# A change to a kernel

A Trainium2 kernel in raw Bass. Each change is traced through the code before it is run; then its result is given, and at the end why.

## The inputs

The reference program's inputs, by name, type and shape:

~~~text
L0_attn_hidden_states: float32 [1, 2048, 1024]
L0_attn_wq: float32 [1024, 1024]
L0_attn_bq: float32 [1024]
L0_attn_wk: float32 [1024, 1024]
L0_attn_bk: float32 [1024]
L0_attn_wv: float32 [1024, 1024]
L0_attn_bv: float32 [1024]
L0_attn_wl: float32 [1024, 1024]
L0_attn_bl: float32 [1024]
L0_ffn_w1: float32 [2752, 1024]
L0_ffn_w2: float32 [2752, 1024]
L0_ffn_w3: float32 [1024, 2752]
~~~

## The kernel

This version passes the check below. Parts that the changes do not touch are left out, as marked.

~~~python
from contextlib import ExitStack
import numpy as np
import concourse.bass as bass
from concourse import mybir
F32 = mybir.dt.float32
F16 = mybir.dt.float16
I32 = mybir.dt.int32
I8 = mybir.dt.int8
ALU = mybir.AluOpType
ACT = mybir.ActivationFunctionType
AX = mybir.AxisListType
ALL_MAX = bass.bass_isa.ReduceOp.max
P = 128
QUAD = 32
BANK = 512
# ... lines 16 to 25 left out
LEVELS = len(NF4) - 1
BOUNDS = (NF4[:-1] + NF4[1:]) * np.float32(0.5)
def strict_compare(bound):
# ... lines 29 to 31 left out
    for k in range(2000):
# ... lines 33 to 35 left out
        if best is None or off < best[0]:
# ... lines 37 to 42 left out
SIGN_RING = 5
class Count:
# ... lines 45 to 51 left out
    def wait(self, eng):
        eng.wait_ge(self.sem, self.base + self.off)
def layer(nc, x, wq, bq, wk, bk, wv, bv, w1, w2, w3, out):
    TOK, E = x.shape[-2:]
    FF = w1.shape[0]
    HD = QUAD
    HEADS = E // HD
    C = E // P
    T = TOK // P
    SB = TOK // BANK
    FT = FF // P
    REST = FF - FT * P
    NB = E // BLOCK
    HALVES = E // BANK
    GROUP = 2
    UNITS = 3 * (FT + 1)
    x_dram = x.rearrange("a s e -> (a s) e")
    x1_dram = nc.dram_tensor("x1", [TOK, E], F32).ap()
    x2_hi_dram = nc.dram_tensor("x2_hi_dram", [TOK, E], F16).ap()
    x2_lo_dram = nc.dram_tensor("x2_lo_dram", [TOK, E], F16).ap()
    with ExitStack() as whole:
        def sem(name):
            return whole.enter_context(nc.semaphore(name))
        def keep(name, shape, dt=F32):
            return whole.enter_context(nc.sbuf_tensor(name, shape, dt))
        bank = whole.enter_context(nc.psum_tensor("bank", [P, 8, BANK], F32))
# ... lines 78 to 80 left out
        absmax = keep("absmax", [P, FT + 1, 3, NB])
# ... lines 82 to 98 left out
        def both(attend_program, feed_program, eng):
            feed = feed_program(eng)
            attend_program(eng, feed)
# ... lines 102 to 119 left out
def attention(nc, g):
    C, T, E, NB, FT, REST, HEADS, HD, HALVES = (g[k] for k in "C T E NB FT REST HEADS HD HALVES".split())
    bank, ident, sem = g["bank"], g["ident"], g["sem"]
# ... lines 123 to 126 left out
    x_dram, x1_dram, x2_hi_dram, x2_lo_dram = (g[k] for k in "x_dram x1_dram x2_hi_dram x2_lo_dram".split())
    w_qkv = [g["wq"], g["wk"], g["wv"]]
    b_qkv = [g["bq"], g["bk"], g["bv"]]
    w1, w2, w3 = g["w1"], g["w2"], g["w3"]
    seq = Count(dve_seq)
# ... lines 132 to 139 stand in the diff
        with nc.sbuf_tensor("w_raw0", [P, C, E], F32) as w_raw0:
            pass
        bias = sb("bias", [P, 3, E])
        x_nat = sb("x_nat", [P, 2, E])
        x_res = sb("x_res", [P, E])
        xT_hi = sb("xT_hi", [P, 2, C, P], F16)
        xT_lo = sb("xT_lo", [P, 2, C, P], F16)
# ... lines 147 to 172 left out
        def moments(dve, rows, part, mv, ve, ready):
            for h in range(2):
                last = nc.vector.bn_stats(part[:, h], rows[:, h * BANK:(h + 1) * BANK])
# ... lines 176 to 191 left out
        def turn(rows, done):
            for h in range(2):
                for c in range(4 * h, 4 * h + 4):
                    last = nc.tensor.transpose(bank[:, TURN + h, (c % 4) * P:(c % 4 + 1) * P], rows[:, c * P:(c + 1) * P], ident[:])
                last.then_inc(done, 1)
        def split_hi(act, n, hi, turned, hi_done):
            for h in range(2):
                act.wait_ge(turned, 2 * n + h + 1)
                nc.scalar.activation(hi[:, 4 * h:4 * h + 4].rearrange("p c s -> p (c s)"), bank[:, TURN + h],
                                     ACT.Copy, scale=X_SCALE).then_inc(hi_done, 1)
        def split_lo(dve, n, lo, hi, hi_done, lo_done):
            for h in range(2):
                dve.wait_ge(hi_done, 2 * n + h + 1)
                nc.vector.scalar_tensor_tensor(lo[:, 4 * h:4 * h + 4].rearrange("p c s -> p (c s)"), bank[:, TURN + h], X_SCALE,
                                               hi[:, 4 * h:4 * h + 4].rearrange("p c s -> p (c s)"),
                                               ALU.mult, ALU.subtract).then_inc(lo_done, 1)
        RING = 4
        FILLS = C * 2
        PART = C // LOADS
# ... lines 211 to 213 left out
        with (nc.sbuf_tensor("w_raw1", [P, C, E], F32) as w_raw1, nc.sbuf_tensor("w_raw2", [P, C, E], F32) as w_raw2,
              nc.sbuf_tensor("part_max", [P, 3, LOADS], F32) as part_max,
              nc.sbuf_tensor("lo_abs", [P, E], F16) as lo_abs, nc.Block() as block):
            w_raw = [w_raw0, w_raw1, w_raw2]
            @block.sync
            def _(sp):
                for m in range(3):
                    rows = w_qkv[m].rearrange("(t p) d -> p t d", p=P)
                    for k in range(LOADS):
                        part = slice(k * PART, (k + 1) * PART)
# ... lines 224 to 227 left out
                for m in range(3):
                    sp.dma_start(bias[:, m], b_qkv[m].rearrange("(o n) -> o n", o=1).to_broadcast([P, E])).then_inc(bias_in, 16)
# ... lines 230 to 248 left out
            def _(dve):
# ... lines 250 to 256 left out
                def find_scale(m):
                    col = slice(m, m + 1)
# ... lines 259 to 268 left out
                for k in range(LOADS):
                    look(0, k)
                find_scale(0)
                for m in range(3):
                    dve.wait_ge(scale_set, m + 1)
# ... lines 274 to 280 stand in the diff
                        if m < 2 and f in LOOKS:
                            look(m + 1, LOOKS[f])
                        elif m < 2 and f == SCALE:
                            find_scale(m + 1)
                        elif m == 2 and f == STATS:
# ... lines 286 to 288 left out
                split_lo(dve, 0, xT_lo[:, 0], xT_hi[:, 0], x_hi_done, x_lo_done)
                dve.wait_ge(lo_looked, 3 * C)
                nc.vector.tensor_reduce(lo_sum[:, 0:1], lo_sums[:], AX.X, ALU.max).then_inc(lo_sum_ready, 1)
            @block.scalar
            def _(act):
                def look_at_lo(q):
# ... lines 295 to 301 stand in the diff
                    for f in range(FILLS):
# ... lines 303 to 309 stand in the diff
                split_hi(act, 0, xT_hi[:, 0], x_turned, x_hi_done)
                look_at_lo(3 * C - 1)
            @block.tensor
            def _(pe):
                pe.wait_ge(consts_set, 5 + LEVELS)
                for m in range(3):
                    for k in range(LOADS):
                        pe.wait_ge(w_in[m][k], 16)
                    for f in range(FILLS):
                        n = m * FILLS + f
                        c, half = f // 2, f % 2
                        if n >= RING:
                            pe.wait_ge(w_lo_done, n - RING + 1)
                        for j in range(BANK // P):
                            t = half * (BANK // P) + j
                            last = nc.tensor.transpose(bank[:, n % RING, j * P:(j + 1) * P],
# ... lines 326 to 329 left out
        x2_hi = sb("x2_hi", [P, C, P], F16)
        x2_lo = sb("x2_lo", [P, C, P], F16)
        qkv = sb("qkv", [P, 3, E])
# ... lines 333 to 338 left out
        flipped = sb("flipped", [P, E])
        ff_raw = sb("ff_raw", [P, E])
# ... lines 341 to 345 left out
        projected = sem("projected")
# ... lines 347 to 369 left out
        absmax_done = sem("absmax_done")
        PROJ_RING = 4
        mixing = bank[:, 4:6].rearrange("p b n -> p (b n)")
        scores = mixing.rearrange("p (t h) -> p t h", h=HEADS)
        context = mixing.rearrange("p (t d) -> p t d", d=HD)
        quadrants = [slice(a * QUAD, (a + 1) * QUAD) for a in range(P // QUAD)]
        LOOP = (T - 4) // 2
# ... lines 377 to 404 stand in the diff
                sp.wait_ge(absmax_done, j + 1)
                if m == 2:
                    sp.sem_inc(held, 1)
                if m < 2:
                    sp.dma_start(ff_raw[0:rows], (w1, w2)[m][bass.ds(first, rows), :]).then_inc(ff_in, 16)
                else:
                    sp.dma_start(ff_raw[:, 0:C * rows].rearrange("p (t h) -> p t h", t=C),
# ... lines 412 to 418 stand in the diff
                if normalize and not (it is None and n + 2 >= T):
                    sp.wait_ge(x_turned, 2 * n + 2)
                    load_x(sp, n + 2, u)
                for look in todo[:1]:
                    load_ff(*look)
# ... lines 424 to 429 stand in the diff
                    sp.wait_ge(x2_turned, 2 * (n - 1))
                    load_res(sp, n - 1)
                for look in todo[4:]:
                    load_ff(*look)
                if end:
                    sp.wait_ge(x2_lo_done, 2 * n)
# ... lines 436 to 442 stand in the diff
            sp.wait_ge(x1_out, 16 * T)
            sp.wait_ge(x2_out, 32 * (T + 1))
        def gpsimd(pool, feed):
            def step(n, u, it, project=True, normalize=True, attend=True, end=True, feed=None):
                if normalize:
                    inv_std(pool, n + 1)
                if end:
                    pool.wait_ge(ctx_ready, n - 1)
                    pool.wait_ge(res_in, 16 * (n - 1))
                    nc.gpsimd.tensor_tensor(x_res[:], x_res[:], flipped[:], ALU.add).then_inc(res_done, 1)
                    pool.wait_ge(var2_ready, n - 1)
                    nc.gpsimd.tensor_tensor(rstd2[:], var_eps2[:], power[:, 0:1], ALU.pow).then_inc(rstd2_ready, 1)
                if feed and attend:
                    next(feed)
# ... lines 457 to 463 stand in the diff
                i = 2 * m + h
                cols = slice(h * BANK, (h + 1) * BANK)
                dve.wait_ge(projected, 6 * n + i + 1)
                nc.vector.scalar_tensor_tensor(qkv[:, m, cols], bank[:, (6 * u + i) % PROJ_RING], un_scale[:, m:m + 1],
                                               bias[:, m, cols], ALU.mult, ALU.add).then_inc(evacuated, 1)
            def look_at(tile, m, j, rows):
                dve.wait_ge(ff_in, 16 * (j + 1))
                if m < 2:
                    part, blocks = slice(0, rows), NB
                else:
                    part, blocks = slice(0, P), C * rows // BLOCK
# ... lines 475 to 478 left out
                nc.vector.tensor_reduce(to, ff_raw[part, 0:blocks * BLOCK].rearrange("p (b e) -> p b e", e=BLOCK),
                                        AX.X, ALU.max, apply_absolute_value=True).then_inc(absmax_done, 1)
            def step(n, u, it, project=True, normalize=True, attend=True, end=True, feed=None):
                todo = looks(n, u, it)
# ... lines 483 to 485 left out
                if it is not None:
                    seq.at(before_loop + it * (2 * MARKS) + u * MARKS)
# ... lines 488 to 495 left out
                if attend:
# ... lines 497 to 499 left out
                                        qkv[:, 2].rearrange("p (h d) -> p d h", d=HD)).then_inc(v_ready, 1)
                if normalize:
                    norm_apply(dve, n + 1, 1 - u)
                look()
# ... lines 504 to 518 stand in the diff
                    seq.wait(dve)
                    nc.vector.tensor_tensor(probs[:], scores, row_max[:].unsqueeze(2).to_broadcast([P, QUAD, HEADS]),
                                            ALU.subtract).then_inc(centered, 1)
                    if feed:
                        next(feed)
# ... lines 524 to 528 left out
                if feed:
                    next(feed)
                if attend:
                    dve.wait_ge(exp_done, n)
                    if end:
                        dve.wait_ge(res_done, n - 1)
                    nc.vector.transpose(flipped[:].rearrange("p (t h) -> p t h", h=HEADS), probs[:]).then_inc(p_ready, 1)
                if normalize:
                    split_lo(dve, n + 1, xT_lo[:, 1 - u], xT_hi[:, 1 - u], x_hi_done, x_lo_done)
                if attend:
# ... lines 539 to 545 stand in the diff
                    if not (it is None and n == 0):
# ... lines 547 to 552 stand in the diff
                look()
                if project:
                    evacuate(n, u, 1, 1)
                    dve.wait_ge(evacuated, 6 * n + 4)
                    nc.vector.transpose(kT[:].rearrange("p t h -> p h t"),
# ... lines 558 to 568 stand in the diff
                    assert seq.off == MARKS
                    if u == 1:
                        seq.at(before_loop + LOOP * 2 * MARKS)
            before_loop = 3 * 4 + 2 * 2 + 2 + 5
            dve.sem_inc(absmax_done, 1)
# ... lines 574 to 577 left out
            dve.wait_ge(bias_in, 48)
            all_steps(dve, step, feed)
        def scalar(act, feed):
            def place(diag, compact, done):
                for rows in quadrants:
# ... lines 583 to 595 stand in the diff
                if attend:
                    act.wait_ge(p_ready, n)
# ... lines 598 to 603 stand in the diff
                if project:
                    act.wait_ge(q_ready, n + 1)
# ... lines 606 to 611 stand in the diff
            def project_one(n, u, it, m, with_lo, between=None):
                for h in range(2):
                    i = 2 * m + h
                    to = bank[:, (6 * u + i) % PROJ_RING]
                    cols = slice(h * BANK, (h + 1) * BANK)
                    if not (it is None and n == 0 and i < PROJ_RING):
# ... lines 618 to 627 stand in the diff
                        ins = nc.tensor.matmul(to, x, w, start=j == 0, stop=j == len(passes) - 1)
                        if j == len(passes) - 1:
                            ins.then_inc(projected, 1)
                        slot = h * len(passes) + j - skip
                        if between and slot >= 0:
                            between(slot * QUAD // slots, (slot + 1) * QUAD // slots)
            def step(n, u, it, project=True, normalize=True, attend=True, end=True, feed=None,
# ... lines 635 to 653 left out
                if project:
                    pe.wait_ge(x_lo_done, 2 * n + 2)
                    project_one(n, u, it, 0, with_lo, score if attend else None)
                elif attend:
                    score(0, QUAD)
                if normalize:
# ... lines 660 to 663 left out
                if project:
                    project_one(n, u, it, 1, with_lo)
                if end:
                    pe.wait_ge(normed2, n - 1)
                    if normalize:
                        pe.wait_ge(x_lo_done, 2 * (n + 2))
                    else:
                        pe.wait_ge(x2_lo_done, 2 * (n - 1))
                    turn(x_res[:], x2_turned)
                if project:
# ... lines 674 to 693 stand in the diff
    C, T, E, NB, FT, REST, SB, HALVES, GROUP, UNITS = (g[k] for k in "C T E NB FT REST SB HALVES GROUP UNITS".split())
    bank, ident, sem = g["bank"], g["ident"], g["sem"]
    absmax, compare_bias, power = (g[k] for k in "absmax compare_bias power".split())
    top, top_all, pow2, inv_pow2, w_scale, un_scale = (g[k] for k in "top top_all pow2 inv_pow2 w_scale un_scale".split())
    x1_dram, x2_hi_dram, x2_lo_dram, out = (g[k] for k in "x1_dram x2_hi_dram x2_lo_dram out".split())
# ... lines 699 to 701 left out
    ROUNDS = (FT + 1) // GROUP
    ST_BLOCK = BANK // P
    UNIT = ((0, 0), (1, 0), (0, 1), (1, 1), (2, 0), (2, 1), (0, 2), (1, 2), (0, 3))
    AHEAD = 3
    WINDOWS = 6
    STEP_STARTS = (0, 16, 32, 48, 64, 77, 6 * LEVELS)
    with ExitStack() as mine:
# ... lines 709 to 724 stand in the diff
        acc = sb("acc", [P, T, E])
        spare = codes[:, 1]
        squares = spare[:, 0:(FT + 1) * 2 * NB].rearrange("p (t m b) -> p t m b", m=2, b=NB)
        norms = spare[:, (FT + 1) * 2 * NB:][:, 0:(FT + 1) * 2].rearrange("p (t m) -> p t m", m=2)
        norm_prod = spare[:, (FT + 1) * 2 * (NB + 1):][:, 0:FT + 1]
# ... lines 730 to 758 left out
        def down_bank(st, h):
            return bank[:, (GATE, UP)[h]] if st % 2 == 0 else bank[:, DOWN + h]
        def rows_of(m, size):
            return (size, E) if m < 2 else (P, C * size)
        def per_block(table, r, v, size):
            m, ahead = UNIT[v]
            rows, cols = rows_of(m, size)
# ... lines 766 to 769 left out
            return part.unsqueeze(2).to_broadcast([rows, cols // BLOCK, BLOCK])
        def rounds(eng, body):
            with eng.Fori(0, ROUNDS - 2) as r:
                body(r, FULL)
            body(ROUNDS - 2, (P, P, P, REST))
            body(ROUNDS - 1, (P, REST, 0, 0))
# ... lines 776 to 780 left out
        FULL = (P, P, P, P)
        first_units = [[(v, k) for k in range(LEVELS)] for v in range(AHEAD)]
        def portion(steps, i, n):
            return steps[i * len(steps) // n:(i + 1) * len(steps) // n]
        def ring(v, k):
            return (LEVELS * v + k) % SIGN_RING
        def split_parts(w12T, w3T, m, par, h, size):
            if m == 1 and size < P:
                return (w12T[:, par, 0, 4 * h:4 * h + 4, size:2 * size],
                        bank[:, TURN + h].rearrange("p (c s) -> p c s", s=P)[:, :, 0:size])
            if m < 2:
                return (w12T[:, par, m, 4 * h:4 * h + 4, 0:size],
                        bank[:, TURN + h].rearrange("p (c s) -> p c s", s=P)[:, :, 0:size])
            return w3T[0:size, par, h * BANK:(h + 1) * BANK], bank[0:size, TURN + h]
        def sync(sp):
            def load(r, v, size):
                m, ahead = UNIT[v]
                rows, cols = rows_of(m, size)
# ... lines 799 to 804 left out
                if m < 2:
                    sp.dma_start(w_nat[0:rows, slot], (w1, w2)[m][bass.ds(first, rows), :]).then_inc(w_in[slot], 16)
                else:
                    sp.dma_start(w_nat[:, slot, 0:cols].rearrange("p (t h) -> p t h", t=C),
# ... lines 809 to 812 left out
                        load(r, AHEAD + w, size_of(AHEAD + w, sizes))
            def load_tokens(b):
                tiles = slice(b * ST_BLOCK, (b + 1) * ST_BLOCK)
                for part, dram in ((x2T_hi, x2_hi_dram), (x2T_lo, x2_lo_dram)):
                    sp.dma_start(part[:, tiles].rearrange("p t c s -> p t (c s)"),
# ... lines 818 to 823 stand in the diff
            yield
            for b in range(1, SB):
                load_tokens(b)
            rounds(sp, body)
            for st in range(T):
                sp.wait_ge(down_read[0], (ROUNDS - 1) * T + st + 3)
                sp.wait_ge(summed, (ROUNDS - 1) * T + st + 1 + 2)
                sp.dma_start(out_dram[st * P:(st + 1) * P, :], acc[:, st]).then_inc(stored, 16)
            sp.wait_ge(stored, 16 * T)
        def gpsimd(pool):
            def divide(r, v, size):
                m, _ = UNIT[v]
                rows, cols = rows_of(m, size)
                slot = v % 2
                pool.wait_ge(w_in[slot], (r * 3 + v // 2 + 1) * 16)
                part = w_nat[0:rows, slot, 0:cols].rearrange("p (b e) -> p b e", e=BLOCK)
                nc.gpsimd.tensor_tensor(part, part, per_block(inv_absmax, r, v, size), ALU.mult).then_inc(divided, 1)
            def times_absmax(r, v, size):
                rows, cols = rows_of(UNIT[v][0], size)
                pool.wait_ge(sign_used, (r * 6 + v + 1) * LEVELS + SIGN_RING)
                part = codes[0:rows, v % 2, 0:cols].rearrange("p (b e) -> p b e", e=BLOCK)
                nc.gpsimd.tensor_tensor(part, part, per_block(absmax, r, v, size), ALU.mult).then_inc(rounded, 1)
            def hidden_lo(r, p, sb_, rows):
                tile, par = r * 2 + p, sb_ % 2
                cols = slice(sb_ * BANK, (sb_ + 1) * BANK)
                pool.wait_ge(h_hi_done, tile * SB + sb_ + 1)
                nc.gpsimd.tensor_tensor(hT_lo[0:rows, p, cols], hidden[0:rows, par], hT_hi[0:rows, p, cols],
                                        ALU.subtract).then_inc(h_lo_done[par], 1)
            def add_down(r, st):
                pool.wait_ge(acc_in, 16 * SB)
                pool.wait_ge(down_read[1], r * T + st + 3)
                nc.gpsimd.tensor_tensor(acc[:, st, BANK:], acc[:, st, BANK:], down_part[:, st % 2], ALU.add).then_inc(summed, 1)
            def body(r, sizes):
                for w in range(WINDOWS):
# ... lines 858 to 867 left out
                    else:
                        for i in range(T // 2):
                            add_down(r, (w - 4) * (T // 2) + i)
# ... lines 871 to 873 left out
            pool.wait_ge(inv_ready, 1)
            divide(0, 0, P)
            pool.wait_ge(ff_max, 1)
            nc.gpsimd.partition_all_reduce(top_all[:], top[:], P, ALL_MAX).then_inc(ff_max_all, 1)
# ... lines 878 to 883 stand in the diff
            for v in range(1, AHEAD):
                divide(0, v + 1, P)
                times_absmax(0, v, P)
            pool.wait_ge(inv_ready, 2)
            rounds(pool, body)
        def scalar(act):
            def compare(r, steps, sizes):
                for v, k in steps:
                    size = size_of(v, sizes)
                    rows, cols = rows_of(UNIT[v][0], size)
                    unit = r * 6 + v
                    if k == 0:
                        act.wait_ge(divided, unit + 1)
                    act.wait_ge(sign_used, unit * LEVELS + k + 1)
                    nc.scalar.activation(signs[0:rows, ring(v, k), 0:cols], w_nat[0:rows, v % 2, 0:cols], ACT.Sign,
                                         scale=COMPARE[k][0], bias=compare_bias[0:rows, k:k + 1]).then_inc(sign_set, 1)
            def turned_hi(r, v, size):
                m, ahead = UNIT[v]
                par = ahead % 2
                for h in range(HALVES):
                    act.wait_ge(w_turned, (r * 6 + v) * HALVES + h + 1)
                    dst, src = split_parts(w12T_hi, w3T_hi, m, par, h, size)
                    nc.scalar.activation(dst, src, ACT.Copy).then_inc(w_hi_done, 1)
            def silu(r, p, sb_, rows):
# ... lines 908 to 910 left out
                nc.scalar.activation(hidden[0:rows, par], bank[0:rows, GATE + par], ACT.Silu,
                                     scale=un_scale[0:rows, 0:1]).then_inc(silu_done, 1)
            def hidden_hi(r, p, sb_, rows):
                tile, par = r * 2 + p, sb_ % 2
                act.wait_ge(hidden_done[par], tile * 2 + sb_ // 2 + 2)
                nc.scalar.activation(hT_hi[0:rows, p, sb_ * BANK:(sb_ + 1) * BANK], hidden[0:rows, par], ACT.Copy).then_inc(h_hi_done, 1)
            def drain(r, st):
                act.wait_ge(down_done[1], r * T + st + 1)
                act.wait_ge(summed, r * T + st + 1)
                nc.scalar.activation(down_part[:, st % 2], down_bank(st, 1), ACT.Copy,
                                     scale=un_scale[:, 2:3]).then_inc(down_read[1], 1)
            def body(r, sizes):
                for w in range(WINDOWS):
                    v = AHEAD + w
                    steps, turn = steps_of(w, sizes), size_of(v - 1, sizes)
                    if w < 4:
                        compare(r, portion(steps, 0, 4), sizes)
                        if w > 0:
                            hidden_hi(r, (w - 1) // 2, (w - 1) % 2 * 2 + 1, sizes[(w - 1) // 2])
                        compare(r, portion(steps, 1, 4), sizes)
# ... lines 931 to 933 left out
                        compare(r, portion(steps, 2, 4), sizes)
                        hidden_hi(r, w // 2, w % 2 * 2, sizes[w // 2])
                        compare(r, portion(steps, 3, 4), sizes)
                        silu(r, w // 2, w % 2 * 2 + 1, sizes[w // 2])
                        continue
                    tiles = T // 2
                    for i in range(tiles):
                        compare(r, portion(steps, i, tiles), sizes)
                        if w == 4 and i == 1:
                            hidden_hi(r, 1, SB - 1, sizes[1])
# ... lines 944 to 954 stand in the diff
            compare(0, first_units[1][10:], FULL)
            turned_hi(0, 1, P)
            compare(0, first_units[2], FULL)
            for b in range(SB):
                tiles = slice(b * ST_BLOCK, (b + 1) * ST_BLOCK)
                act.dma_start(acc[:, tiles], x1_dram.rearrange("(t p) e -> p t e", p=P)[:, tiles]).then_inc(acc_in, 16)
            rounds(act, body)
        def vector(dve):
            V = nc.vector
            def sum_steps(r, steps, sizes):
                for v, k in steps:
                    rows, cols = rows_of(UNIT[v][0], size_of(v, sizes))
                    unit = r * 6 + v
                    total = codes[0:rows, v % 2, 0:cols]
                    dve.wait_ge(sign_set, unit * LEVELS + k + 1)
                    part = signs[0:rows, ring(v, k), 0:cols]
                    if k == 0 and v >= 2:
                        dve.wait_ge(w_turned, (unit - 1) * HALVES)
                    for h, (done, credit) in enumerate(((left_sum, 0), (sign_used, SIGN_RING))):
                        half = slice(h * cols // 2, (h + 1) * cols // 2)
                        if k == 0:
                            V.tensor_scalar(total[:, half], part[:, half], HALF_STEP[0], None, ALU.mult).then_inc(done, 1)
                        else:
                            dve.wait_ge(done, unit * LEVELS + credit + k)
                            V.scalar_tensor_tensor(total[:, half], part[:, half], HALF_STEP[k], total[:, half],
                                                   ALU.mult, ALU.add).then_inc(done, 1)
# ... lines 981 to 988 left out
            def hidden_value(r, p, sb_, rows):
# ... lines 990 to 992 left out
                    dve.wait_ge(up_done, tile * SB + sb_ + 1)
                up = bank[0:rows, UP + par] if rows == P else bank[rows:2 * rows, GATE + par]
                V.scalar_tensor_tensor(hidden[0:rows, par], up, un_scale[0:rows, 1:2], hidden[0:rows, par],
                                       ALU.mult, ALU.mult).then_inc(hidden_done[par], 1)
# ... lines 997 to 1003 stand in the diff
                    then(V.tensor_reduce(top[:, m:m + 1], absmax[:, :, m], AX.XY, ALU.max))
                then(V.tensor_tensor(squares, absmax[:, :, 0:2], absmax[:, :, 0:2], ALU.mult))
# ... lines 1006 to 1013 stand in the diff
                then(V.reciprocal(inv_pow2[:], pow2[:]))
                then(V.tensor_scalar(w_scale[:, 0:3], inv_pow2[:, 0:3], 2.0 ** 14, None, ALU.mult))
# ... lines 1016 to 1021 stand in the diff
            def add_down(r, st):
                dve.wait_ge(acc_in, 16 * SB)
                dve.wait_ge(down_done[0], r * T + st + 1)
                V.scalar_tensor_tensor(acc[:, st, 0:BANK], down_bank(st, 0), un_scale[:, 2:3], acc[:, st, 0:BANK],
                                       ALU.mult, ALU.add).then_inc(down_read[0], 1)
            def body(r, sizes):
                for w in range(WINDOWS):
                    v = AHEAD + w
                    steps, turn = steps_of(w, sizes), size_of(v - 1, sizes)
                    if w < 4:
                        sum_steps(r, portion(steps, 0, 2), sizes)
# ... lines 1033 to 1035 left out
                        sum_steps(r, portion(steps, 1, 2), sizes)
                        hidden_value(r, w // 2, w % 2 * 2 + 1, sizes[w // 2])
                        continue
                    tiles = T // 2
                    for i in range(tiles):
                        add_down(r, (w - 4) * tiles + i)
# ... lines 1042 to 1047 stand in the diff
                dve.sem_inc(h_lo_done[i], 1)
# ... lines 1049 to 1068 stand in the diff
            rounds(dve, body)
        def tensor(pe):
            def turn(r, v, size):
                m, _ = UNIT[v]
                unit, slot = r * 6 + v, v % 2
                pe.wait_ge(rounded, unit + 1)
                pe.wait_ge(w_lo_done, unit * HALVES)
                for h in range(HALVES):
                    for c in range(4 * h, 4 * h + 4):
                        if m < 2:
                            last = nc.tensor.transpose(bank[:, TURN + h, c % 4 * P:c % 4 * P + size],
                                                       codes[0:size, slot, c * P:(c + 1) * P], ident[0:size, 0:size])
                        else:
                            last = nc.tensor.transpose(bank[0:size, TURN + h, c % 4 * P:(c % 4 + 1) * P],
                                                       codes[:, slot, c * size:(c + 1) * size], ident[:])
                    last.then_inc(w_turned, 1)
            def gate_up(r, p, sb_, rows):
                tile, par = r * 2 + p, sb_ % 2
                toks = slice(sb_ * ST_BLOCK, (sb_ + 1) * ST_BLOCK)
                pe.wait_ge(x2_in[sb_], 32)
                pe.wait_ge(hidden_done[par], tile * 2 + sb_ // 2 + 1)
                if p == 0 and sb_ == 0:
                    for h in range(HALVES):
                        pe.wait_ge(down_read[h], r * T + 1)
# ... lines 1093 to 1096 left out
                for m, to, done, outs in products:
# ... lines 1098 to 1100 left out
                    dst = bank[0:outs, to + par]
                    for c in range(C):
                        hi, lo = w12T_hi[:, p, m, c, 0:outs], w12T_lo[:, p, m, c, 0:outs]
                        nc.tensor.matmul(dst, hi, x2T_hi[:, toks, c], start=c == 0, stop=False)
                        nc.tensor.matmul(dst, hi, x2T_lo[:, toks, c], start=False, stop=False)
                        last = nc.tensor.matmul(dst, lo, x2T_hi[:, toks, c], start=False, stop=c == C - 1)
                    last.then_inc(done, 1)
            def down(r, st, rows):
                toks = slice(st * P, (st + 1) * P)
# ... lines 1110 to 1114 left out
                for h in range(HALVES):
                    cols = slice(h * BANK, (h + 1) * BANK)
                    pe.wait_ge(down_read[h], r * T + st + 1)
                    for p in range(GROUP):
                        k = slice(0, rows[p])
                        dst = down_bank(st, h)
                        nc.tensor.matmul(dst, hT_hi[k, p, toks], w3T_hi[k, p, cols], start=p == 0, stop=False)
                        nc.tensor.matmul(dst, hT_hi[k, p, toks], w3T_lo[k, p, cols], start=False, stop=False)
                        last = nc.tensor.matmul(dst, hT_lo[k, p, toks], w3T_hi[k, p, cols], start=False, stop=p == GROUP - 1)
                    last.then_inc(down_done[h], 1)
            def body(r, sizes):
                for w in range(WINDOWS):
# ... lines 1127 to 1136 left out
                    for i in range(T // 2):
                        down(r, (w - 4) * (T // 2) + i, sizes[0:GROUP])
                        if i == T // 4 - 1 and size:
# ... lines 1140 to 1142 left out
            yield
# ... lines 1144 to 1148 left out
def kernel(**inputs):
# ... lines 1150 to 1153 left out
    for name in _INS:
        a = np.ascontiguousarray(inputs[name])
        arrays[f"in_{name}"] = a
        args.append(nc.dram_tensor(f"in_{name}", a.shape, mybir.dt.from_np(a.dtype), kind="ExternalInput").ap())
# ... lines 1158 to 1162 left out
~~~

## The check

Each version is built for the chip and then run in the instruction-level simulator with its race detector on. The run must end, and the outputs must be finite and agree with the reference within bounds. A version can fail by a data race, a semaphore race, a deadlock, NaN or inf, wrong values, a read of memory that it has not written, or a refusal by the build. The simulator fills memory that was never written with NaN and refuses most reads of bytes that still belong to an earlier tile.

## Change 1, to the kernel above

~~~diff
--- before.py
+++ after.py
@@ -132,8 +132,8 @@
     with ExitStack() as mine:
         def sb(name, shape, dt=F32):
             return mine.enter_context(nc.sbuf_tensor(name, shape, dt))
-        wT_hi = sb("wT_hi", [P, C, 3, E], F16)
-        wT_lo = sb("wT_lo", [P, C, 3, E], F16)
+        wT_hi = sb("wT_hi", [P, 3, C, E], F16)
+        wT_lo = sb("wT_lo", [P, 3, C, E], F16)
         LOADS = 8
         lo_sums = sb("lo_sums", [P, 3 * C])
         lo_sum = sb("lo_sum", [P, 2])
@@ -274,7 +274,7 @@
                     for f in range(FILLS):
                         n = m * FILLS + f
                         c, half = f // 2, f % 2
-                        dst = (slice(None), c, m, slice(half * BANK, half * BANK + BANK))
+                        dst = (slice(None), m, c, slice(half * BANK, half * BANK + BANK))
                         dve.wait_ge(w_hi_done, n + 1)
                         nc.vector.scalar_tensor_tensor(wT_lo[dst], bank[:, n % RING], w_scale[:, m:m + 1], wT_hi[dst],
                                                        ALU.mult, ALU.subtract).then_inc(w_lo_done, 1)
@@ -295,7 +295,7 @@
                     act.wait_ge(w_lo_done, 2 * q + 2)
                     if q > 0:
                         act.wait_ge(lo_looked, q)
-                    nc.scalar.activation(lo_abs[:], wT_lo[:, q % C, q // C], ACT.Abs,
+                    nc.scalar.activation(lo_abs[:], wT_lo[:, q // C, q % C], ACT.Abs,
                                          accum_out=lo_sums[:, q:q + 1]).then_inc(lo_looked, 1)
                 for m in range(3):
                     act.wait_ge(scale_set, m + 1)
@@ -303,7 +303,7 @@
                         n = m * FILLS + f
                         c, half = f // 2, f % 2
                         act.wait_ge(w_turned, n + 1)
-                        nc.scalar.activation(wT_hi[:, c, m, half * BANK:half * BANK + BANK], bank[:, n % RING],
+                        nc.scalar.activation(wT_hi[:, m, c, half * BANK:half * BANK + BANK], bank[:, n % RING],
                                              ACT.Copy, scale=w_scale[:, m:m + 1]).then_inc(w_hi_done, 1)
                         if half == 1 and n > 1:
                             look_at_lo(n // 2 - 1)
@@ -377,28 +377,28 @@
         MARKS = 7
         def all_steps(eng, step, feed):
             first_steps(step)
-            middle_steps(eng, step)
+            middle_steps(eng, step, feed)
             last_steps(step, feed)
         def first_steps(step):
             step(0, 0, None, attend=False, end=False)
             step(1, 1, None, end=False)
-        def middle_steps(eng, step):
+        def middle_steps(eng, step, feed):
             with eng.Fori(0, LOOP) as it:
                 for u in range(2):
                     step(it * 2 + 2 + u, u, it)
             step(T - 2, 0, None)
-            step(T - 1, 1, None, normalize=False)
+            step(T - 1, 1, None, normalize=False, feed=feed)
         def last_steps(step, feed):
             step(T, 0, None, project=False, normalize=False, feed=feed)
             step(T + 1, 1, None, project=False, normalize=False, attend=False, feed=feed)
-        IN_LOOP = (5, 4)
-        assert FT == 2 + 3 * LOOP + 1 and REST
+        IN_STEP = (5, 4)
+        assert FT == 3 + 3 * LOOP and REST
         def looks(n, u, it):
-            if it is not None:
-                places = [u * IN_LOOP[0] + k for k in range(IN_LOOP[u])]
-                return [(it * 3 + 2 + q // 3, q % 3, it * 9 + 6 + q, P) for q in places]
-            tile = {0: 0, 1: 1, T - 2: FT - 1, T - 1: FT}.get(n)
-            return [] if tile is None else [(tile, m, tile * 3 + m, P if tile < FT else REST) for m in range(3)]
+            if it is None and n > 1:
+                return [(FT, m, FT * 3 + m, REST) for m in range(3)] if n == T - 2 else []
+            before = 0 if it is None else it + 1
+            places = [u * IN_STEP[0] + k for k in range(IN_STEP[u])]
+            return [(before * 3 + q // 3, q % 3, before * 9 + q, P) for q in places]
         def sync(sp, feed):
             def load_ff(tile, m, j, rows):
                 first = tile * P
@@ -412,7 +412,7 @@
                                  w3.rearrange("(t p) h -> p t h", p=P)[:, :, bass.ds(first, rows)]).then_inc(ff_in, 16)
             def step(n, u, it, project=True, normalize=True, attend=True, end=True, feed=None):
                 todo = looks(n, u, it)
-                if feed and attend:
+                if feed and attend and not project:
                     sp.wait_ge(projected, 6 * n)
                     sp.wait_ge(evacuated, 6 * n)
                     next(feed)
@@ -424,6 +424,9 @@
                 if end:
                     sp.wait_ge(res_done, n - 1)
                     sp.dma_start(x1_dram[bass.ds((n - 2) * P, P), :], x_res[:]).then_inc(x1_out, 16)
+                if feed and project:
+                    sp.wait_ge(projected, 6 * n + 2)
+                    next(feed)
                 for look in todo[1:4]:
                     load_ff(*look)
                 if end and attend:
@@ -436,7 +439,7 @@
                     sp.sem_inc(held, 1)
                     for dram, part in ((x2_hi_dram, x2_hi), (x2_lo_dram, x2_lo)):
                         sp.dma_start(dram[bass.ds((n - 2) * P, P), :], part[:].rearrange("p c s -> p (c s)")).then_inc(x2_out, 16)
-                if feed and attend:
+                if feed and attend and not project:
                     next(feed)
             sp.sem_inc(x2_out, 32)
             all_steps(sp, step, feed)
@@ -457,7 +460,7 @@
             pool.memset(q_diag[:], 0.0).then_inc(diag_zero, 1)
             pool.memset(p_diag[:], 0.0).then_inc(diag_zero, 1)
             first_steps(step)
-            middle_steps(pool, step)
+            middle_steps(pool, step, feed)
             last_steps(step, feed)
         def vector(dve, feed):
             def evacuate(n, u, m, h):
@@ -504,15 +507,16 @@
                 if end:
                     dve.wait_ge(res_done, n - 1)
                     moments(dve, x_res[:], stats2, mean_var2, var_eps2, var2_ready)
-                if feed and attend:
-                    dve.wait_ge(absmax_done, 3 * FT + 3 + 1)
-                if feed:
+                if feed and not project:
                     next(feed)
                 if project:
                     evacuate(n, u, 0, 0)
                 look()
                 if project:
                     evacuate(n, u, 0, 1)
+                if feed and project:
+                    dve.wait_ge(absmax_done, 3 * FT + 3 + 1)
+                    next(feed)
                 if attend:
                     dve.wait_ge(scores_done, n)
                     seq.mark(nc.vector.tensor_reduce(row_max[:], scores, AX.X, ALU.max))
@@ -539,7 +543,7 @@
                     seq.mark(nc.vector.tensor_reduce(row_sum[:], probs[:], AX.X, ALU.add))
                     seq.wait(dve)
                     seq.mark(nc.vector.reciprocal(inv_sum[:], row_sum[:]))
-                    if feed:
+                    if feed and not project:
                         next(feed)
                 if project:
                     dve.wait_ge(evacuated, 6 * n + 2)
@@ -547,6 +551,8 @@
                         dve.wait_ge(q_placed, n)
                     nc.vector.transpose(qT[:].rearrange("p t h -> p h t"),
                                         qkv[:, 0].rearrange("p (h d) -> p h d", d=HD)).then_inc(q_ready, 1)
+                if feed and project:
+                    next(feed)
                 look()
                 if project:
                     evacuate(n, u, 1, 0)
@@ -558,11 +564,11 @@
                                         qkv[:, 1].rearrange("p (h d) -> p h d", d=HD)).then_inc(k_ready, 1)
                 if end:
                     split_lo(dve, n - 2, x2_lo, x2_hi, x2_hi_done, x2_lo_done)
-                if feed and attend:
-                    next(feed)
                 look()
                 if project:
                     evacuate(n, u, 2, 0)
+                if feed and attend:
+                    next(feed)
                 if it is not None or n + 2 < T:
                     norm_stats(dve, n + 2, u, n // 2 + 2 if it is None else it + 3)
                 if it is not None:
@@ -583,13 +589,13 @@
                     last = nc.scalar.activation(diag[rows, :, rows], compact[rows].rearrange("p (t h) -> p t h", h=HEADS), ACT.Copy)
                 last.then_inc(done, 1)
             def step(n, u, it, project=True, normalize=True, attend=True, end=True, feed=None):
-                if feed:
+                if feed and not project:
                     next(feed)
                 if attend:
                     act.wait_ge(centered, n)
                     flat = probs[:].rearrange("p t h -> p (t h)")
                     nc.scalar.activation(flat, flat, ACT.Exp, scale=float(1 / np.sqrt(np.float32(HD)))).then_inc(exp_done, 1)
-                if feed and attend:
+                if feed and attend and not project:
                     next(feed)
                 if normalize:
                     split_hi(act, n + 1, xT_hi[:, 1 - u], x_turned, x_hi_done)
@@ -598,6 +604,8 @@
                     if end:
                         act.wait_ge(context_done, n - 1)
                     place(p_diag, flipped[:], p_placed)
+                if feed and project:
+                    next(feed)
                 if end:
                     act.wait_ge(x2_out, 32 * (n - 1))
                     split_hi(act, n - 2, x2_hi, x2_turned, x2_hi_done)
@@ -606,6 +614,8 @@
                     if attend:
                         act.wait_ge(scores_done, n)
                     place(q_diag, qT[:].rearrange("p t h -> p (t h)"), q_placed)
+                if feed and project:
+                    next(feed)
             act.wait_ge(diag_zero, 2)
             all_steps(act, step, feed)
         def tensor(pe, feed):
@@ -618,10 +628,10 @@
                         pe.wait_ge(evacuated, 6 * n + i + 1 - PROJ_RING)
                     passes = []
                     for c in range(C):
-                        passes.append((xT_hi[:, u, c], wT_hi[:, c, m, cols]))
+                        passes.append((xT_hi[:, u, c], wT_hi[:, m, c, cols]))
                         if with_lo:
-                            passes.append((xT_hi[:, u, c], wT_lo[:, c, m, cols]))
-                        passes.append((xT_lo[:, u, c], wT_hi[:, c, m, cols]))
+                            passes.append((xT_hi[:, u, c], wT_lo[:, m, c, cols]))
+                        passes.append((xT_lo[:, u, c], wT_hi[:, m, c, cols]))
                     skip = len(passes) * 2 // 3 if with_lo else len(passes) // 2
                     slots = 2 * len(passes) - skip
                     for j, (x, w) in enumerate(passes):
@@ -674,20 +684,20 @@
                     project_one(n, u, it, 2, with_lo, mix if attend else None)
                 elif attend:
                     mix(0, QUAD)
-                if feed:
+                if feed and not project:
                     pe.wait_ge(x2_lo_done, 2 * n)
-                if feed and attend:
-                    next(feed)
+                    if attend:
+                        next(feed)
             def step_with_lo(n, u, it, **parts):
                 step(n, u, it, with_lo=True, **parts)
             pe.wait_ge(lo_known, 1)
             has_lo = pe.value_load(lo_sum[0:1, 1:2].bitcast(I32))
             with pe.If(has_lo != 0):
                 first_steps(step_with_lo)
-                middle_steps(pe, step_with_lo)
+                middle_steps(pe, step_with_lo, feed)
             with pe.Else():
                 first_steps(step)
-                middle_steps(pe, step)
+                middle_steps(pe, step, feed)
             last_steps(step, feed)
         return sync, gpsimd, vector, scalar, tensor
 def feed_forward(nc, g):
@@ -709,16 +719,16 @@
         def sb(name, shape, dt=F32):
             return mine.enter_context(nc.sbuf_tensor(name, shape, dt))
         inv_absmax = sb("inv_absmax", [P, FT + 1, 3, NB])
+        codes = sb("codes", [P, 2, E])
         w12T_hi = sb("w12T_hi", [P, 2, 2, C, P], F16)
         w12T_lo = sb("w12T_lo", [P, 2, 2, C, P], F16)
         w3T_hi = sb("w3T_hi", [P, 2, E], F16)
         w3T_lo = sb("w3T_lo", [P, 2, E], F16)
         hT_hi = sb("hT_hi", [P, 2, SB * BANK], F16)
+        hidden = sb("hidden", [P, 2, BANK])
+        w_nat = sb("w_nat", [P, 2, E])
+        signs = sb("signs", [P, SIGN_RING, E], I8)
         hT_lo = sb("hT_lo", [P, 2, SB * BANK], F16)
-        w_nat = sb("w_nat", [P, 2, E])
-        codes = sb("codes", [P, 2, E])
-        signs = sb("signs", [P, SIGN_RING, E], I8)
-        hidden = sb("hidden", [P, 2, BANK])
         down_part = sb("down_part", [P, 2, BANK])
         x2T_hi = sb("x2T_hi", [P, T, C, P], F16)
         x2T_lo = sb("x2T_lo", [P, T, C, P], F16)
@@ -818,6 +828,7 @@
                                  dram.rearrange("(t p) f -> p t f", p=P)[:, tiles]).then_inc(x2_in[b], 16)
             for v in range(2):
                 load(0, v, P)
+            yield
             load_tokens(0)
             yield
             load(0, 2, P)
@@ -878,6 +889,7 @@
             pool.wait_ge(ff_floor, 1)
             nc.gpsimd.tensor_tensor(top_all[:, 3:4], pow2[:, 3:4], power[:, 1:2], ALU.pow).then_inc(ff_root, 1)
             divide(0, 1, P)
+            yield
             pool.wait_ge(scaled, 1)
             times_absmax(0, 0, P)
             yield
@@ -944,11 +956,15 @@
                         drain(r, (w - 4) * tiles + i)
                         if i == tiles // 2 - 1 and turn:
                             turned_hi(r, v - 1, turn)
-            compare(0, first_units[0][:3], FULL)
-            yield
-            compare(0, first_units[0][3:5], FULL)
-            yield
-            compare(0, first_units[0][5:], FULL)
+            compare(0, first_units[0][:2], FULL)
+            yield
+            compare(0, first_units[0][2:8], FULL)
+            yield
+            compare(0, first_units[0][8:10], FULL)
+            yield
+            compare(0, first_units[0][10:12], FULL)
+            yield
+            compare(0, first_units[0][12:], FULL)
             compare(0, first_units[1][:10], FULL)
             turned_hi(0, 0, P)
             yield
@@ -997,7 +1013,7 @@
             def then(ins):
                 seq.mark(ins)
                 seq.wait(dve)
-            def set_scales():
+            def look_at_scales():
                 then(V.tensor_scalar(inv_absmax[:], absmax[:], TINY, None, ALU.max))
                 V.reciprocal(inv_absmax[:, 0:2], inv_absmax[:, 0:2]).then_inc(inv_ready, 1)
                 for m in range(3):
@@ -1006,8 +1022,10 @@
                 then(V.tensor_reduce(norms, squares, AX.X, ALU.add))
                 then(V.tensor_tensor(norm_prod, norms[:, :, 0], norms[:, :, 1], ALU.mult))
                 V.tensor_reduce(top[:, 3:4], norm_prod, AX.X, ALU.max).then_inc(ff_max, 1)
+            def floor_scales():
                 dve.wait_ge(ff_max_all, 1)
                 V.tensor_scalar(pow2[:], top_all[:], TINY, None, ALU.max).then_inc(ff_floor, 1)
+            def set_scales():
                 dve.wait_ge(ff_root, 1)
                 then(V.tensor_copy(pow2[:, 3:4], top_all[:, 3:4]))
                 then(V.tensor_scalar(pow2[:].bitcast(I32), pow2[:].bitcast(I32), EXPONENT_BITS, None, ALU.bitwise_and))
@@ -1016,6 +1034,7 @@
                 for m in range(3):
                     last = V.tensor_scalar(absmax[:, :, m], absmax[:, :, m], w_scale[:, m:m + 1], None, ALU.mult)
                 last.then_inc(scaled, 1)
+            def set_un_scales():
                 then(V.tensor_scalar(un_scale[:, 0:2], pow2[:, 0:2], 2.0 ** -14 / X_SCALE, None, ALU.mult))
                 then(V.tensor_scalar(un_scale[:, 1:2], un_scale[:, 1:2], inv_pow2[:, 3:4], 2.0 ** -2, ALU.mult, ALU.mult))
                 then(V.tensor_scalar(un_scale[:, 2:3], pow2[:, 2:3], pow2[:, 3:4], 2.0 ** (2 - 14), ALU.mult, ALU.mult))
@@ -1042,6 +1061,10 @@
                         sum_steps(r, portion(steps, i, tiles), sizes)
                         if i == tiles // 2 - 1 and turn:
                             turned_lo(r, v - 1, turn)
+            look_at_scales()
+            yield
+            floor_scales()
+            yield
             set_scales()
             for i in range(2):
                 dve.sem_inc(hidden_done[i], 1)
@@ -1049,20 +1072,26 @@
                 dve.sem_inc(down_read[i], 2)
             dve.sem_inc(sign_used, SIGN_RING)
             yield
-            sum_steps(0, first_units[0][:3], FULL)
-            yield
-            yield
-            sum_steps(0, first_units[0][3:9], FULL)
-            yield
-            sum_steps(0, first_units[0][9:], FULL)
-            sum_steps(0, first_units[1][:5], FULL)
+            sum_steps(0, first_units[0][:2], FULL)
+            yield
+            sum_steps(0, first_units[0][2:8], FULL)
+            yield
+            set_un_scales()
+            sum_steps(0, first_units[0][8:10], FULL)
+            yield
+            sum_steps(0, first_units[0][10:12], FULL)
+            yield
+            yield
+            sum_steps(0, first_units[0][12:], FULL)
+            sum_steps(0, first_units[1][:2], FULL)
+            yield
+            sum_steps(0, first_units[1][2:10], FULL)
             yield
             turned_lo(0, 0, P)
-            sum_steps(0, first_units[1][5:8], FULL)
-            yield
-            sum_steps(0, first_units[1][8:10], FULL)
-            yield
-            sum_steps(0, first_units[1][10:], FULL)
+            sum_steps(0, first_units[1][10:13], FULL)
+            yield
+            sum_steps(0, first_units[1][13:], FULL)
+            yield
             turned_lo(0, 1, P)
             sum_steps(0, first_units[2], FULL)
             V.reciprocal(inv_absmax[:, 2:], inv_absmax[:, 2:]).then_inc(inv_ready, 1)
~~~

### Trace

1. The hunks, in order.
 - `wT_hi`, `wT_lo` go from `[P, C, 3, E]` to `[P, 3, C, E]`. Index changes follow in DVE `dst`, `look_at_lo`, the ACT copy and PE `passes`.
 - `middle_steps` passes `feed` to step T-1. `looks` is rewritten with `IN_STEP`.
 - Sync gets a `next(feed)` after `projected` reaches 6n+2. Pool gets one more call through its unchanged `if feed and attend`.
 - DVE and ACT `next(feed)` sites are split by `project`. PE keeps its feed for `not project`.
 - Feed SBUF tensors are reordered. Sync, Pool, ACT and DVE feed programs get more yields, and `set_scales` is cut into four functions.

2. Layout of wT. Writers are ACT `wT_hi[:, m, c, ...]` and DVE `dst = (slice(None), m, c, ...)`; readers are `wT_lo[:, q // C, q % C]` and PE `wT_hi[:, m, c, cols]`. For q=9, q//8=1 and q%8=1, which is m=1, c=1, as written by n=18 and 19. All agree, so this closes.

3. Sizes. Two halves of four c blocks give C=8 and E=1024. `tile * 2 + sb_ // 2` fits SB=4, so T=16, LOOP=6 and FT=21. `spare` holds 1024 floats and must take 44*(NB+1)+22, so NB is at most 21 and 16 fits.

4. Looks. Steps 0 and 1 give j=0..4 and 5..8; it=0 gives 9..17; it=5 ends at j=62, tile 20; step T-2 gives 63..65. DVE has five `look()` sites per step, enough for five entries. `absmax_done` ends at 66+1, and `3 * FT + 3 + 1` is 67. Closed.

5. Does the early feed touch live weights? If the feed stack starts at the same base, `inv_absmax` takes 0..4224 and `codes` 4224..12416, inside the 16384 bytes of `wT_hi` m=0. The next five tensors, 8192+8192+4096+4096+8192, end at 45184; `hidden` ends at 49280, `w_nat` at 57472, `signs` at 62592. The last two lie in `wT_lo` m=0 (49152..65536). Sync loads `w_nat` after `projected` 6n+2, the end of m=0 at n=T-1; DVE writes `codes` after `evacuate(n, u, 0, 1)`, which waits for the same count. ACT writes `signs` behind `divided`, behind `w_in`. The reuse is ordered.

6. Does the feed overwrite scales still in use? Attention's `evacuate` reads `un_scale[:, m:m + 1]` in step T-1. `set_un_scales` runs only in DVE's sixth portion, in step T on the same queue, after the step T-1 evacuations. The write comes last, behind DVE's own wait for `evacuated` 6T in step T; the `evacuated` waits of the old path are not the deciding point for the deadlock question below.

7. Yield counts.
 - Sync: one in T-1, two in T, three yields.
 - Pool: one in T-1, one in T, two yields.
 - DVE T-1: after evacuate(0,1), after `centered`, the bare `if feed`, after `q_ready`, after evacuate(2,0), so #1 to #5. Step T gives #6 to #10. Step T+1 gives #11, at `if feed and not project` after `moments`, and #12, at the bare `if feed`.
 - ACT: #1 and #2 in T-1, #3 and #4 in T, #5 at the start of T+1.
 Twelve DVE and five ACT yields match.

8. Can T-1 lock? DVE #2 waits `ff_max_all`; Pool needs `inv_ready` (#1), `w_in[0]`, `ff_max`, all available. Pool then waits `ff_floor`, which #2 gives. ACT #2 compares k=2..7; k=7 waits `sign_used` 8, so DVE must have consumed three steps. DVE #4 does two, #5 the third, and reaching #5 needs `x2_hi_done`, which ACT produces before #2. No cycle.

9. Step T. DVE #9 sums u0[12:] and u1[:2], needing `sign_set` up to 17. ACT #5 issues u0[12:] and u1[:10] at the start of T+1; ACT's waits in between, `p_ready`, `context_done`, `x2_out` and `x2_turned` in step T, rest on DVE work before #9 as far as printed. DVE #10 sums u1[2:10], needing `sign_set` 25, which is exactly what #5 supplies. This closes with nothing to spare.

10. Step T+1. DVE issues `moments(...)` and then #11: `turned_lo(0, 0, P)` and `sum_steps(0, first_units[1][10:13], FULL)`. LEVELS is 15 (4-bit NF4), so k=10 waits `sign_set` 15+10+1=26. Who supplies the 26th? ACT's #5 ends at the yield after `turned_hi(0, 0, P)`, at 25. `compare(0, first_units[1][10:], FULL)` stands after that yield, and ACT has no further `next` in T+1, since its other sites need `attend` or `project`.

11. Can ACT leave its step T+1 first? After #5, `end` gives `split_hi(act, n - 2, x2_hi, x2_turned, ...)`, waiting `x2_turned` 2(T-1)+1=31. That tile is turned by PE only in step T+1, after `pe.wait_ge(normed2, n - 1)`, count T=16, one per end step. The line that increments `normed2` is left out. It must follow the variance: DVE `moments` gives `var2_ready`, Pool gives `rstd2_ready`, and only then can x_res be normalized. The printed Pool and ACT steps hold no such operation, and DVE's printed code runs straight from `moments` into #11. So the normalization lies after #11 on DVE's queue, which the Trainium skill calls strict FIFO.

12. The cycle: DVE waits `sign_set` 26 from ACT; ACT waits `x2_turned` 31 from PE; PE waits `normed2` 16 from DVE behind the blocked wait. Does the earlier split avoid it? There T+1 summed only u1[5:8] and u1[8:10], within the ten comparisons already issued. The change moves u1[10:13] ahead of its producer, and no other engine increments `sign_set` in the printed code.

13. Weighing. The weight reuse and scale writes found no race; the stop in step T+1 arises on every schedule. The forecast is a hang at DVE portion #11, with the unprinted `normed2` line as the remaining doubt.

Verdict before the run: it deadlocks (chance of passing: 7 in 100).

### Result

The version deadlocked.

~~~text
DeadlockException: Deadlock detected!
simulate(): machine quiescent with 17 timeline(s) still parked — deadlock:
  core 0 I-1008: parked on SemWait { wait: SyncWait { sync_type: semaphore, id: 169, ant_name: Some("x2_lo_done"), wait_mode: sem_ge_imm, wait_value: Some(34), wait_reg: None }, receive_overhead_ns: 0 }
  core 0 I-1250: parked on SemWait { wait: SyncWait { sync_type: semaphore, id: 191, ant_name: Some("sign_used"), wait_mode: sem_ge_imm, wait_value: Some(35), wait_reg: None }, receive_overhead_ns: 35 }
  core 0 I-2457: parked on SemWait { wait: SyncWait { sync_type: semaphore, id: 189, ant_name: Some("sign_set"), wait_mode: sem_ge_imm, wait_value: Some(26), wait_reg: None }, receive_overhead_ns: 11 }
  core 0 I-4543: parked on SemWait { wait: SyncWait { sync_type: semaphore, id: 167, ant_name: Some("x2_turned"), wait_mode: sem_ge_imm, wait_value: Some(31), wait_reg: None }, receive_overhead_ns: 8 }
[cut]
~~~

## Trying a fix

Steps 10 to 12 found this fault: the `sign_set` 26 wait is DVE's portion #11, and `x2_turned` 31 is ACT's in step T+1. A repair must issue `first_units[1][10:]` before ACT's last yield. That keeps DVE's new portions, which already release the ring credits those comparisons need.

~~~diff
--- before.py
+++ after.py
@@ -968,6 +968,6 @@
             compare(0, first_units[1][:10], FULL)
             turned_hi(0, 0, P)
-            yield
             compare(0, first_units[1][10:], FULL)
+            yield
             turned_hi(0, 1, P)
             compare(0, first_units[2], FULL)
~~~

ACT #5 now raises `sign_set` to 30, enough for DVE #11 (28) and #12 (30). Its last comparison waits for `sign_used` 30, that is 25 consumed steps plus `SIGN_RING`; DVE #10 ends at exactly 25 and needs only `sign_set` 25. Yield counts and space stay unchanged. The remaining risk is a left-out dependency or a race later in the feed that the deadlock hid; both look small. Chance of passing: 88 in 100.

The patched version passed the check.

The run confirms that the patched version completes with correct values in the simulator; it was not run on a chip. The patch cures the fault. ACT's `split_hi` of step T+1 now stands behind five more comparisons. Moving DVE's sums of `first_units[1][10:]` behind its last `yield` is another place to mend, untested, so the try's "must" was too strict.

## Why change 1 failed

The deciding rule is that an engine's queue runs in order: the Trainium skill's PSUM page calls the ScalarE and VectorE queues strict FIFO. A wait in one engine's portion must therefore be met by portions that the other engine reaches without it. Before the change, DVE's portions in step T+1 stopped at `first_units[1][8:10]`, within the ten comparisons that ACT had already issued. A chip would hang too; not run.

The trace in hindsight. The forecast was right and for the real cause. Steps 10 to 12 decided it: 25 comparisons issued against a wait for 26. The 25 is counted from the code. Step 11 rested on the left-out `normed2` line. The message supports it through ACT parked in step T+1, but the PE entry is cut, so PE's wait on 16 stays likely. Step 5's reuse of weight space and step 8's early waits stand unchanged in the patched version, which passed; that settles them for the simulator.

To carry over. When portions of interleaved per-engine generators are re-cut, count for each consumer portion the producer increments from all portions that the producer reaches without waiting for that consumer portion or for anything queued behind it. To find those portions, check what else the producer must wait for between one portion and the next.
